# A change to a kernel

A Trainium2 kernel in raw Bass for eight cores. Each change is traced through the code before it is run; then its result is given, and at the end why.

## The inputs

From the reference program:

~~~python
kernel_name = 'mk_seq_postln_d1_jaxref_1024_7bf56a'
~~~

The reference program's inputs, by name, type and shape, before any split over the cores:

~~~text
L0_attn_h: float32 [8, 4096, 1024]
L0_attn_W_dkv: float32 [1024, 128]
L0_attn_b_dkv: float32 [128]
L0_attn_W_dq: float32 [1024, 128]
L0_attn_b_dq: float32 [128]
L0_attn_W_uk: float32 [128, 768]
L0_attn_b_uk: float32 [768]
L0_attn_W_uv: float32 [128, 1024]
L0_attn_b_uv: float32 [1024]
L0_attn_W_uq: float32 [128, 768]
L0_attn_b_uq: float32 [768]
L0_attn_W_qr: float32 [128, 256]
L0_attn_b_qr: float32 [256]
L0_attn_W_kr: float32 [1024, 256]
L0_attn_b_kr: float32 [256]
L0_attn_W_o: float32 [1024, 1024]
L0_attn_b_o: float32 [1024]
L0_ffn_kernel: float32 [1024, 1024]
L0_ffn_bias: float32 [1024]
L0_ffn_a: float32 [1024, 16]
L0_ffn_b: float32 [16, 1024]
~~~

## The kernel

This version passes the check below. Parts that the changes do not touch are left out, as marked.

~~~python
import numpy as np
import ml_dtypes
import concourse.bass as bass
import concourse.mybir as mybir
from concourse.bass_utils import run_bass_kernel_spmd
from contextlib import ExitStack
F32 = mybir.dt.float32
BF16 = mybir.dt.bfloat16
AF = mybir.ActivationFunctionType
ALU = mybir.AluOpType
AX = mybir.AxisListType
bfdt = ml_dtypes.bfloat16
D = 1024
H = 16
NP = H // 2
RANK = 16
MAGIC = 12582912.0
def _host_layout(inp, S):
    f32 = np.float32
    W_uq = np.asarray(inp["L0_attn_W_uq"], f32)
    W_uk = np.asarray(inp["L0_attn_W_uk"], f32)
    b_uq = np.asarray(inp["L0_attn_b_uq"], f32)
# ... lines 23 to 27 left out
    def cat_nope(W, b):
        Wc = np.zeros((W.shape[0], 128 * NP), f32)
        bc = np.zeros((128, NP), f32)
        for p in range(NP):
            Wc[:, 128 * p + 0:128 * p + 48] = W[:, 96 * p:96 * p + 48]
            Wc[:, 128 * p + 64:128 * p + 112] = W[:, 96 * p + 48:96 * p + 96]
            bc[0:48, p] = b[96 * p:96 * p + 48]
            bc[64:112, p] = b[96 * p + 48:96 * p + 96]
        return Wc, bc
    Wq_cat, bq_cat = cat_nope(W_uq, b_uq)
    Wk_cat, bk_cat = cat_nope(W_uk, b_uk)
    def jm(Wr, br):
        Wj = np.zeros((Wr.shape[0], 256), f32)
        bj = np.zeros((128, 2), f32)
        for h in range(16):
            for j in range(8):
                for blk in range(2):
                    Wj[:, 128 * blk + 16 * j + h] = Wr[:, 16 * h + 8 * blk + j]
                    bj[16 * j + h, blk] = br[16 * h + 8 * blk + j]
        return Wj, bj
# ... lines 48 to 80 left out
SEMS = (
    "ld_small", "ld_buv", "ld_wdkv", "ld_wdq", "ld_wkr", "ld_wk", "ld_wuv", "ld_wq", "ld_tail",
    "ld_ht0", "ld_ht1", "ld_ht2", "ld_ht3", "ld_tabk", "ld_tabq", "st_cq0", "st_cq1", "st_rk",
    "ld_krot", "ld_cq", "st_rqa", "st_rqc",
    "ld_qr0", "ld_qr1", "ld_qr2", "ld_qr3", "ld_qr4", "ld_qr5", "ld_qr6", "ld_qr7",
    "ld_rec", "st_wo", "st_wf", "ld_wj0", "ld_wj1", "st_max", "ld_max",
    "ld_wo0", "ld_wo1", "ld_wo2", "ld_wo3", "ld_wf0", "ld_wf1", "ld_wf2", "ld_wf3", "ld_wfk",
    "ld_x0", "ld_x1", "st_x0", "st_x1", "st_out0", "st_out1",
    "ld_xe0", "ld_xe1", "ld_xe2", "ld_xe3", "st_end",
    "init", "bias_in", "x1b_done", "bias_e",
    "mm_ckv", "mm_cq", "mm_kr", "mm_kn", "mm_v", "s_done", "pv_done", "mm_misc",
    "mm_oe", "tr_e", "mm_ze", "mm_fe",
    "ev_ckv", "ev_cq", "ev_kr", "ev_kn", "exp_done", "ln_act", "x1b_e", "x1t_e", "fin_e", "lnr_e",
    "rope_k", "ev_v", "rope_q", "ev_misc", "den_free", "rec_done", "nrm_done", "ln_dve",
    "wj_free", "wq1", "wqz", "wscl", "add_e", "bn_e", "mv_e", "x1_e", "z_e", "nb_e",
)
def build_program(S):
    NQT = S // 512
    NKC = S // 128
    NSP = S // 512
    NPAIR = NQT * NP
    NG = NPAIR * NKC
    TU = NP * NKC
    LAST = NQT - 1
    nc = bass.Bass("TRN2", target_bir_lowering=False)
    dr = {}
    def din(name, shape, dt=F32):
        dr[name] = nc.dram_tensor(name, list(shape), dt, kind="ExternalInput").ap()
# ... lines 109 to 133 left out
    out_d = nc.dram_tensor("out", [S, D], F32, kind="ExternalOutput").ap()
    def scratch(name, shape, dt):
        return nc.dram_tensor(name, list(shape), dt, kind="Internal").ap()
# ... lines 137 to 143 left out
    sbt = nc.alloc_sbuf_tensor
# ... lines 145 to 150 left out
    X = sbt("X", [128, 2048], F32)
# ... lines 152 to 169 left out
    bdkv_sb = sbt("bdkv_sb", [128, 1], F32)
    bdq_sb = sbt("bdq_sb", [128, 1], F32)
    bqc_sb = sbt("bqc_sb", [128, NP], F32)
    bkc_sb = sbt("bkc_sb", [128, NP], F32)
    bqr_sb = sbt("bqr_sb", [128, 2], F32)
    bkr_sb = sbt("bkr_sb", [128, 2], F32)
    eps_sb = sbt("eps_sb", [128, 1], F32)
    bns = sbt("bns", [128, 12], F32)
    mv = sbt("mv", [128, 2], F32)
    lnv = sbt("lnv", [128, 1], F32)
    rstd = sbt("rstd", [128, 1], F32)
    gmax = sbt("gmax", [128, 9], F32)
    scl = sbt("scl", [128, 3], F32)
    wjs = sbt("wjs", [128, 4 * 32], F32)
    assert nc.sbuf_bytes_remaining >= 0
    PS = nc.alloc_psum_tensor("PS", [128, 4096], F32)
    PSb = PS.ap().bitcast(BF16)
    def bank(b):
        return PS[:, 512 * b:512 * (b + 1)]
    def Xh(n, half):
        return X[:, 1024 * (n % 2) + 512 * half:1024 * (n % 2) + 512 * (half + 1)]
    def Xt(n):
        return X[:, 1024 * (n % 2):1024 * (n % 2 + 1)]
    def osb_pair(qt, p):
        o = 4096 * (qt % 2) + 512 * p
        return osb[:, o:o + 512]
    def osb_tok(qt, sub, c):
        o = 4096 * (qt % 2) + 512 * c + 128 * sub
        return osb[:, o:o + 128]
    def osb_sub(qt, sub):
        o = 4096 * (qt % 2)
        return osb[:, o:o + 4096].rearrange("p (c t) -> p c t", t=512)[
            :, :, 128 * sub:128 * (sub + 1)]
# ... lines 203 to 214 left out
    XE = [KsbF[:, 4096 + 1024 * i:4096 + 1024 * (i + 1)] for i in range(4)]
# ... lines 216 to 220 left out
    def at(tile, t, st):
        events.append((tile * 256 + t, len(events), st))
    for T in range(NQT):
        qt, nx = T - 1, T + 1
        tail, more = T > 0, nx < NQT
        seq = []
# ... lines 227 to 234 left out
        if more:
            for k in range(2):
                seq.append((106, ("qr", nx, k)))
            seq.append((112, ("qp", nx, 0)))
            seq.append((112, ("qp", nx, 1)))
        if tail:
            seq.append((114, ("tr", qt, 3)))
        if more:
            seq.append((112, ("qp", nx, 2)))
        if tail:
            for sub in range(4):
                seq.append((122, ("z", qt, sub)))
                for i in range(8):
                    seq.append((122, ("f", qt, sub, i // 4, i % 4)))
        if more:
            for p in range(3, 7):
                seq.append((32 * p + 34, ("qp", nx, p)))
        when = {}
        t = 0.0
        for lo, st in seq:
            t = max(t, lo)
            when[st] = 2 * int(t / 2 + 0.5)
            at(T, when[st], st)
            t += 2.8
        if more:
            at(T, 70.0, ("ql", nx))
            at(T, when["qr", nx, 1] + 1, ("rope", nx))
        if tail:
            ap_t = []
            for ph, kind in ((1, "o"), (2, "f")):
                for sub in range(4):
                    e = when[kind, qt, sub, 1, 3]
                    at(T, e + 2, ("la", qt, ph, sub))
                    at(T, e + 4, ("ap", qt, ph, sub))
                    ap_t.append(e + 4)
            for i in range(4):
                at(T, when["o", qt, 3, 1, i] + 0.1, ("wf", qt, i))
                at(T, when["f", qt, 3, 1, i] + 0.1, ("wo", qt, i))
            for n in range(8):
                at(T, ap_t[n - 2] + 4 if n >= 2 else 1.0 + n, ("xl", qt, 1 + n // 4, n % 4))
    for j in range(16):
        t = 16 + 7 * j if j < 8 else 96 + 10 * (j - 8)
        at(0, t, ("wj", j))
        at(0, (16 + 7 * (j - 2) if j < 10 else 96 + 10 * (j - 10)) + 2 if j >= 2 else 0.5, ("wl", j))
# ... lines 279 to 282 left out
    bg_at = {}
    misc_no = {}
    n_misc = 0
    for k in range(2):
        misc_no["qr", 0, k] = n_misc
        n_misc += 1
    for p in range(NP):
        misc_no["qp", 0, p] = n_misc
        n_misc += 1
    for tm, _, st in events:
        g = int(tm) // 256 * TU + int((tm % 256) * TU / 256)
        bg_at.setdefault(min(g, NG - 1), []).append(st)
    for g in sorted(bg_at):
        for st in bg_at[g]:
            if st[0] in ("qr", "qp", "tr", "z") or (st[0] in ("o", "f") and st[4] == 3):
                misc_no[st] = n_misc
                n_misc += 1
    def misc_of(st):
        return misc_no[st[:4] + (3,)] if st[0] in ("o", "f") else misc_no[st]
    def ln_no(qt, ph, sub):
        return 8 * qt + 4 * (ph - 1) + sub
    ep_at = {}
    for P in range(NPAIR):
        for k, off in enumerate((1, 2, 3, 4, 5, 5, 5 + max(1, NKC // 6))):
            ep_at.setdefault(min((P + 1) * NKC + off, NG), []).append((P, k))
    with ExitStack() as ctx:
        sem = {n: ctx.enter_context(nc.semaphore(n)) for n in SEMS}
        block = ctx.enter_context(nc.Block())
        ld_ht = [sem["ld_ht%d" % b] for b in range(4)]
        st_cq = (sem["st_cq0"], sem["st_cq1"])
        ld_qr = [sem["ld_qr%d" % p] for p in range(8)]
        ld_wj = (sem["ld_wj0"], sem["ld_wj1"])
        ld_wo = [sem["ld_wo%d" % c] for c in range(4)]
# ... lines 316 to 321 left out
        def _(sp):
# ... lines 323 to 326 left out
            def tables_k(s):
                if s:
                    sp.wait_ge(sem["rope_k"], 5 * s)
                sp.dma_start(out=kcos, in_=dr["cosT"][:, 512 * s:512 * (s + 1)]
                             ).then_inc(sem["ld_tabk"], 16)
                sp.dma_start(out=ksin, in_=dr["sinT"][:, 512 * s:512 * (s + 1)]
                             ).then_inc(sem["ld_tabk"], 16)
            def q_step(st):
                qt, par = st[1], st[1] % 2
                tau = 512 * qt
                if st[0] == "ql":
                    sp.wait_ge(st_cq[par], 16 * (qt // 2 + 1))
                    if qt:
                        sp.wait_ge(sem["mm_misc"], misc_no["qp", qt - 1, 7] + 1)
                        sp.wait_ge(sem["rope_q"], 5 * qt)
                    sp.dma_start(out=cq_sb[:, :], in_=cq_scr[:, tau:tau + 512]
# ... lines 343 to 347 left out
                if st[0] == "rope":
                    sp.wait_ge(sem["ev_misc"], misc_no["qr", qt, 1] + 1)
                    sp.dma_start(out=rotq_scr[128:256, 512 * par:512 * (par + 1)],
                                 in_=qrc[:, :]).then_inc(sem["st_rqc"], 16)
# ... lines 352 to 354 left out
                if st[0] == "qp":
                    p = st[2]
                    sp.wait_ge(sem["st_rqc"], 16 * (qt + 1))
                    sp.wait_ge(sem["st_rqa"], 16 * (qt + 1))
                    sp.wait_ge(sem["ev_misc"], misc_no[st] + 1)
                    for r0, hh in ((48, 2 * p), (112, 2 * p + 1)):
                        src = rotq_scr[:, 512 * par:512 * (par + 1)].rearrange(
# ... lines 362 to 367 left out
            for s in range(NSP):
                tau = 512 * s
                sp.wait_ge(sem["ev_kr"], 2 * s + 2)
                sp.dma_start(out=rotk_scr[128:256, tau:tau + 512], in_=krc
                             ).then_inc(sem["st_rk"], 16)
                sp.wait_ge(sem["ev_cq"], s + 1)
                sp.dma_start(out=cq_scr[:, tau:tau + 512], in_=cqst[s % 2]
                             ).then_inc(st_cq[s % 2], 16)
# ... lines 376 to 382 left out
                sp.wait_ge(sem["st_rk"], 32 * (s + 1))
                sp.wait_ge(sem["ev_kn"], 8 * (s + 1))
                for r0, odd in ((48, 0), (112, 1)):
                    src = rotk_scr[:, tau:tau + 512].rearrange(
# ... lines 387 to 393 left out
            def ep_step(P, k):
                if k == 5:
# ... lines 396 to 398 left out
                    for hh in range(2):
                        for q in range(2):
                            for r in range(2):
# ... lines 402 to 405 left out
                                ).then_inc(sem["ld_rec"], 16)
            def tail_step(st):
                if st[0] == "xl":
                    qt, ph, sub = st[1:]
                    n = ln_no(qt, ph, sub)
                    if n < 2:
                        sp.wait_ge(sem["wqz"], 8)
                    elif (n - 2) % 8 < 4:
                        sp.wait_ge(st_x[n % 2], 16 * (2 * ((n - 2) // 8) + (n - 2) % 4 // 2 + 1))
                        sp.wait_ge(sem["x1b_done"], 4 * ((n - 2) // 8) + (n - 2) % 4 + 1)
                    else:
                        sp.wait_ge(st_out[n % 2], 16 * (2 * ((n - 2) // 8) + (n - 2) % 4 // 2 + 1))
                    if ph == 1:
                        src = dr["h"][512 * qt + 128 * sub:512 * qt + 128 * (sub + 1), :]
                    else:
                        sp.wait_ge(st_x[sub % 2], 16 * (2 * qt + sub // 2 + 1))
                        src = x1_scr[128 * sub:128 * (sub + 1), :]
                    sp.dma_start(out=Xt(n), in_=src).then_inc(ld_x[n % 2], 16)
                if st[0] == "ap":
                    qt, ph, sub = st[1:]
                    n = ln_no(qt, ph, sub)
                    sp.wait_ge(sem["ln_dve"], 4 * n + 4)
                    if ph == 1:
                        sp.dma_start(out=x1_scr[128 * sub:128 * (sub + 1), :], in_=Xt(n)
                                     ).then_inc(st_x[n % 2], 16)
                    else:
                        sp.dma_start(out=out_d[512 * qt + 128 * sub:512 * qt + 128 * (sub + 1), :],
                                     in_=Xt(n)).then_inc(st_out[n % 2], 16)
                if st[0] == "wl":
                    j = st[1]
                    if j >= 10:
                        sp.wait_ge(sem["wqz"], j - 9)
                    elif j >= 2:
                        sp.wait_ge(sem["wj_free"], j - 1)
                    else:
                        sp.wait_ge(sem["mm_kr"], 2 * NSP)
                        sp.wait_ge(sem["mm_cq"], NSP)
                    sp.dma_start(out=Xt(j), in_=dr["W_ffn"][128 * (j % 8):128 * (j % 8 + 1), :]
                                 ).then_inc(ld_wj[j % 2], 16)
                if st[0] == "ws":
                    sp.wait_ge(sem["wscl"], 1)
                    sp.dma_start(out=max_scr[0:1, :], in_=gmax[:, 8:9]).then_inc(sem["st_max"], 16)
                    sp.wait_ge(sem["st_max"], 16)
                    sp.dma_start(out=wjs[:, :], in_=max_scr[0:1, :].partition_broadcast(128)
                                 ).then_inc(sem["ld_max"], 16)
                if st[0] == "wj" and st[1] >= 8:
                    c = st[1] - 8
                    sp.wait_ge(sem["wqz"], c + 1)
                    sp.dma_start(out=wf_p[:, 1024 * c:1024 * (c + 1)], in_=x1b[:, :]
                                 ).then_inc(sem["st_wf"], 16)
# ... lines 456 to 476 left out
            for i in range(4):
                for hf in range(2):
                    sp.wait_ge(sem["fin_e"], 2 * i + hf + 1)
                    sp.dma_start(out=out_d[512 * LAST + 128 * i:512 * LAST + 128 * (i + 1),
                                           512 * hf:512 * (hf + 1)],
# ... lines 482 to 486 left out
        def _(gp):
            gp.dma_start(out=wdkv_sb, in_=dr["W_dkv"].rearrange("(c p) n -> p c n", p=128)
                         ).then_inc(sem["ld_wdkv"], 16)
            def load_h(s):
                b = s % 4
                if s >= 4:
                    gp.wait_ge(sem["mm_cq"], s - 3)
                if s >= 2:
                    gp.wait_ge(ld_ht[(s - 2) % 4], 32 * ((s - 2) // 4 + 1))
                for k in range(2):
                    gp.dma_start(
                        out=hTb[b][:, 2048 * k:2048 * (k + 1)].rearrange("p (c t) -> p c t", t=512),
                        in_=dr["hT"][512 * k:512 * (k + 1), 512 * s:512 * (s + 1)].rearrange(
                            "(c p) t -> p c t", p=128)).then_inc(ld_ht[b], 16)
# ... lines 501 to 504 left out
            gp.dma_start(out=wdq_sb, in_=dr["W_dq"].rearrange("(c p) n -> p c n", p=128)
                         ).then_inc(sem["ld_wdq"], 16)
            gp.dma_start(out=wk_sb, in_=dr["Wk_cat"]).then_inc(sem["ld_wk"], 16)
            gp.dma_start(out=wuv_sb, in_=dr["W_uv"]).then_inc(sem["ld_wuv"], 16)
            gp.dma_start(out=buv_sb, in_=dr["b_uv"].partition_broadcast(128)
                         ).then_inc(sem["ld_buv"], 16)
            load_h(1)
            gp.dma_start(out=wq_sb[:, :], in_=dr["Wq_cat"]).then_inc(sem["ld_wq"], 16)
            gp.dma_start(out=wqr_sb[:, :], in_=dr["Wqr_jm"]).then_inc(sem["ld_wq"], 16)
            gp.memset(eps_sb[:, :], 1e-5).then_inc(sem["init"], 1)
            gp.memset(zb_sb[:, :], 0.0).then_inc(sem["init"], 1)
            gp.memset(ones_sb[:, :], 1.0).then_inc(sem["init"], 1)
            for s in range(2, NSP):
                load_h(s)
            gp.dma_start(out=a_sb[:, :].rearrange("p (c n) -> p c n", n=RANK),
                         in_=dr["a_l"].rearrange("(c p) n -> p c n", p=128)
                         ).then_inc(sem["ld_tail"], 16)
            gp.dma_start(out=bpad_sb[:, :], in_=dr["bpad"]).then_inc(sem["ld_tail"], 16)
            gp.wait_ge(sem["ld_krot"], 32 * NSP)
# ... lines 524 to 533 left out
            def tail_step(st):
                if st[0] == "xl":
                    qt, ph, sub = st[1:]
                    n = ln_no(qt, ph, sub)
                    if n == 0:
                        gp.wait_ge(sem["ld_tail"], 64)
                    gp.wait_ge(ld_x[n % 2], 16 * (n // 2 + 1))
                    gp.tensor_tensor(Xt(n), Xt(n), (bo_sb if ph == 1 else bf_sb)[:, :], op=ALU.add
                                     ).then_inc(sem["bias_in"], 1)
                if st[0] == "ap" and st[2] == 1:
                    qt, ph, sub = st[1:]
                    n = ln_no(qt, ph, sub)
                    gp.wait_ge(sem["ln_dve"], 4 * n + 4)
                    if n == 0:
                        gp.wait_ge(sem["st_wf"], 128)
                    elif sub:
                        gp.wait_ge(sem["mm_misc"], misc_no["tr", qt, sub - 1] + 1)
                    else:
                        gp.wait_ge(sem["mm_misc"], misc_no["tr", qt - 1, 3] + 1)
                    gp.tensor_copy(x1b[:, :], Xt(n)).then_inc(sem["x1b_done"], 1)
                if st[0] == "wo":
                    qt, c = st[1:]
                    if qt < 0:
                        gp.wait_ge(sem["st_wo"], 32)
                        gp.wait_ge(sem["mm_cq"], NSP)
                    else:
                        gp.wait_ge(sem["mm_misc"], misc_no["f", qt, 3, 1, 3] + 1)
                    gp.dma_start(out=wbuf[:, 2048 * c:2048 * (c + 1)],
                                 in_=wo_p[:, 2048 * c:2048 * (c + 1)]).then_inc(ld_wo[c], 16)
                if st[0] == "wf":
                    qt, c = st[1:]
                    gp.wait_ge(sem["st_wf"], 128)
                    gp.wait_ge(sem["mm_misc"], misc_no["o", qt, 3, 1, 3] + 1)
                    gp.dma_start(out=wbuf[:, 2048 * c:2048 * (c + 1)],
                                 in_=wf_p[:, 2048 * c:2048 * (c + 1)]).then_inc(ld_wf[c], 16)
            for g in range(NG):
                for st in bg_at.get(g, ()):
                    tail_step(st)
            gp.wait_ge(sem["pv_done"], NG)
            gp.memset(Vsb[:, 4096:4608], 0.0).then_inc(sem["init"], 1)
            for i in range(4):
                gp.wait_ge(ld_xe[i], 16)
                gp.wait_ge(sem["ld_tail"], 64)
                gp.tensor_tensor(XE[i], XE[i], bo_sb[:, :], op=ALU.add).then_inc(sem["bias_e"], 1)
            for i in range(4):
                gp.wait_ge(sem["x1_e"], i + 1)
                gp.tensor_tensor(XE[i], XE[i], bf_sb[:, :], op=ALU.add).then_inc(sem["bias_e"], 1)
        @block.tensor
        def _(pe):
            def q_step(st):
                qt = st[1]
                n = misc_no[st] if st[0] != "rope" else 0
                if st[0] == "qr":
# ... lines 587 to 594 left out
                    pe.matmul(bank(7), wqr_sb[:, 128 * blk:128 * (blk + 1)], cq_sb[:, :]
                              ).then_inc(sem["mm_misc"], 1)
                if st[0] == "qp":
                    p = st[2]
                    pe.wait_ge(sem["ev_misc"], n)
                    pe.matmul(bank(7), wq_sb[:, 128 * p:128 * (p + 1)], cq_sb[:, :]
                              ).then_inc(sem["mm_misc"], 1)
            for s in range(NSP):
                hT = hTb[s % 4]
# ... lines 604 to 607 left out
                else:
                    pe.wait_ge(sem["ev_ckv"], s)
                for c in range(8):
                    m = pe.matmul(bank(0), wdkv_sb[:, 128 * c:128 * (c + 1)],
# ... lines 612 to 615 left out
                else:
                    pe.wait_ge(sem["ev_kr"], 2 * s)
                for blk in range(2):
                    for c in range(8):
# ... lines 620 to 625 left out
                else:
                    pe.wait_ge(sem["ev_cq"], s)
                for c in range(8):
                    m = pe.matmul(bank(1), wdq_sb[:, 128 * c:128 * (c + 1)],
                                  hT[:, 512 * c:512 * (c + 1)], start=(c == 0), stop=(c == 7))
                m.then_inc(sem["mm_cq"], 1)
                pe.wait_ge(sem["ev_ckv"], s + 1)
                if s == 0:
                    pe.wait_ge(sem["ld_wk"], 16)
# ... lines 635 to 637 left out
                for k in range(8):
                    if 8 * s + k >= 2:
                        pe.wait_ge(sem["ev_kn"], 8 * s + k - 1)
                    pe.matmul(bank(4 + k % 2), wk_sb[:, 128 * k:128 * (k + 1)], ckv
                              ).then_inc(sem["mm_kn"], 1)
# ... lines 643 to 652 left out
            def tail_step(st):
                qt = st[1]
                if st[0] == "o":
                    sub, half, c2 = st[2:]
                    if c2 == 0:
                        pe.wait_ge(sem["ev_misc"], misc_of(st))
                    for c in (2 * c2, 2 * c2 + 1):
                        if sub == 0 and half == 0:
                            pe.wait_ge(sem["nrm_done"], NP * qt + c + 1)
                            if c % 2 == 0:
                                pe.wait_ge(ld_wo[c2], 16 * (qt + 1))
                        m = pe.matmul(bank(7), osb_tok(qt, sub, c),
                                      wbuf[:, 1024 * c + 512 * half:1024 * c + 512 * (half + 1)],
                                      start=(c == 0), stop=(c == 7))
                    if c2 == 3:
                        m.then_inc(sem["mm_misc"], 1)
                if st[0] == "tr":
                    sub = st[2]
                    pe.wait_ge(sem["ev_misc"], misc_no[st])
                    pe.wait_ge(sem["x1b_done"], 4 * qt + sub + 1)
                    for c in range(8):
                        t = pe.transpose(PSb[:, 7168 + 128 * c:7168 + 128 * (c + 1)],
                                         x1b[:, 128 * c:128 * (c + 1)], ident_sb[:, :])
                    t.then_inc(sem["mm_misc"], 1)
                if st[0] == "z":
                    sub = st[2]
                    pe.wait_ge(sem["ev_misc"], misc_no[st])
                    if qt == 0 and sub == 0:
                        pe.wait_ge(sem["ld_tail"], 64)
                    for c in range(8):
                        m = pe.matmul(PS[0:16, 3584:3712], a_sb[:, 16 * c:16 * (c + 1)],
                                      osb_tok(qt, sub, c), start=(c == 0), stop=(c == 7))
                    m.then_inc(sem["mm_misc"], 1)
                if st[0] == "f":
                    sub, half, c2 = st[2:]
                    if c2 == 0:
                        pe.wait_ge(sem["ev_misc"], misc_of(st))
                    if sub == 0 and half == 0:
                        pe.wait_ge(ld_wf[c2], 16 * (qt + 1))
                    for c in (2 * c2, 2 * c2 + 1):
                        pe.matmul(bank(7), osb_tok(qt, sub, c),
                                  wbuf[:, 1024 * c + 512 * half:1024 * c + 512 * (half + 1)],
                                  start=(c == 0), stop=False)
                    if c2 == 3:
                        pe.matmul(bank(7), zb_sb[:, :], bpad_sb[:, 512 * half:512 * (half + 1)],
                                  start=False, stop=True).then_inc(sem["mm_misc"], 1)
            def scores(g):
                qt, p, kc = g // TU, (g // NKC) % NP, g % NKC
                b0 = 1024 * (g % 2)
                if g == 0:
                    pe.wait_ge(sem["ev_ckv"], NSP)
                    pe.wait_ge(sem["ev_cq"], NSP)
                    pe.wait_ge(sem["ev_kr"], 2 * NSP)
                    pe.wait_ge(sem["ev_kn"], 8 * NSP)
                    pe.wait_ge(sem["ev_v"], 8 * NSP)
                    pe.wait_ge(sem["ld_krot"], 32 * NSP)
                if g >= 2:
                    pe.wait_ge(sem["exp_done"], g - 1)
                if kc == 0:
                    pe.wait_ge(ld_qr[p], 32 * (qt + 1))
                for hh in range(2):
                    rows = slice(64 * hh, 64 * (hh + 1))
                    k0 = S * p + 128 * kc
                    m = pe.matmul(PS[:, b0 + 512 * hh:b0 + 512 * (hh + 1)],
                                  Ksb[rows, k0:k0 + 128], Qsb[rows, 512 * p:512 * (p + 1)],
                                  tile_position=(64 * hh, 0))
                m.then_inc(sem["s_done"], 1)
            def values(g):
# ... lines 721 to 725 left out
                for u in (g, g + 1):
                    pe.wait_ge(sem["exp_done"], u + 1)
                    p0 = 1024 * (u % 4)
                    for j in range(4):
                        v0 = 1024 * (u % NKC) + 128 * p + 32 * j
                        pe.matmul(PS[32 * j:32 * (j + 1), b0:b0 + 512], Vsb[:, v0:v0 + 32],
                                  Psb[:, p0 + 512 * (j // 2):p0 + 512 * (j // 2 + 1)],
                                  start=first and u == g, stop=last and u > g)
                if g == 0:
                    pe.wait_ge(sem["init"], 3)
                if first and P:
                    pe.wait_ge(sem["den_free"], P)
                for u in (g, g + 1):
                    for j in range(4):
                        p0 = 1024 * (u % 4) + 256 * j
                        m = pe.matmul(PS[32 * j:32 * (j + 1), 3072:3328], ones_sb[:, :],
                                      Psb[:, p0:p0 + 256], start=first and u == g,
                                      stop=last and u > g)
                m.then_inc(sem["pv_done"], 2)
            for g in range(NG):
# ... lines 746 to 753 left out
            values(NG - 2)
            pe.wait_ge(sem["exp_done"], NG)
            pe.wait_ge(sem["ev_misc"], n_misc)
            for i in range(4):
# ... lines 758 to 767 left out
            def turn(i):
                pe.wait_ge(sem["x1b_e"], i + 1)
                pe.wait_ge(sem["add_e"], 2 * i + 2)
                for c in range(8):
                    t = pe.transpose(PSb[:, 2048 * i + 128 * c:2048 * i + 128 * (c + 1)],
                                     x1be[i][:, 128 * c:128 * (c + 1)], ident_sb[:, :])
                t.then_inc(sem["tr_e"], 1)
            def lora(i):
                b0 = 1024 * i + 512
                pe.wait_ge(sem["x1t_e"], i + 1)
                for c in range(8):
                    m = pe.matmul(PS[0:16, b0:b0 + 128], a_sb[:, 16 * c:16 * (c + 1)],
                                  osb_tok(LAST, i, c), start=(c == 0), stop=(c == 7))
                m.then_inc(sem["mm_ze"], 1)
# ... lines 782 to 802 left out
        def _(act):
            for s in range(NSP):
# ... lines 805 to 810 left out
                act.activation(ckv_sb[s % 2], bank(0), AF.Identity, bias=bdkv_sb[:, 0:1]
                               ).then_inc(sem["ev_ckv"], 1)
                if s:
                    act.wait_ge(sem["st_rk"], 32 * s)
                act.wait_ge(sem["mm_kr"], 2 * s + 1)
                act.activation(kra, bank(2), AF.Identity, bias=bkr_sb[:, 0:1]
                               ).then_inc(sem["ev_kr"], 1)
                act.wait_ge(sem["mm_kr"], 2 * s + 2)
                act.activation(krc, bank(3), AF.Identity, bias=bkr_sb[:, 1:2]
                               ).then_inc(sem["ev_kr"], 1)
                act.wait_ge(sem["mm_cq"], s + 1)
                if s >= 2:
                    act.wait_ge(st_cq[s % 2], 16 * (s // 2))
                act.activation(cqst[s % 2], bank(1), AF.Identity, bias=bdq_sb[:, 0:1]
                               ).then_inc(sem["ev_cq"], 1)
                for p in range(NP):
                    act.wait_ge(sem["mm_kn"], 8 * s + p + 1)
                    act.activation(Ksb[:, S * p + tau:S * p + tau + 512], bank(4 + p % 2),
                                   AF.Identity, bias=bkc_sb[:, p:p + 1]).then_inc(sem["ev_kn"], 1)
            def tail_step(st):
                if st[0] == "la":
                    n = ln_no(*st[1:])
                    act.wait_ge(sem["ln_dve"], 4 * n + 3)
                    act.activation(lnv[:, :], mv[:, 1:2], AF.Ln, bias=eps_sb[:, 0:1]
                                   ).then_inc(sem["ln_act"], 1)
                    act.wait_ge(sem["ln_act"], 2 * n + 1)
                    act.activation(rstd[:, :], lnv[:, :], AF.Exp, scale=-0.5
                                   ).then_inc(sem["ln_act"], 1)
            for g in range(NG):
                act.wait_ge(sem["s_done"], g + 1)
                if g >= 4:
                    act.wait_ge(sem["pv_done"], g - 3)
                if g == 0:
                    act.wait_ge(sem["init"], 3)
                act.activation(Psb[:, 1024 * (g % 4):1024 * (g % 4 + 1)],
                               PS[:, 1024 * (g % 2):1024 * (g % 2 + 1)],
                               AF.Exp, scale=0.125).then_inc(sem["exp_done"], 1)
                for st in bg_at.get(g, ()):
                    tail_step(st)
            cell = [wjs[:, 32 * i:32 * (i + 1)] for i in range(4)]
            def inv_std(i, ph):
                c0 = 16 * ph
                n = 4 * ph + i
                act.wait_ge(sem["mv_e"], n + 1)
                act.activation(cell[i][:, c0 + 14:c0 + 15], cell[i][:, c0 + 13:c0 + 14], AF.Ln,
                               bias=eps_sb[:, 0:1]).then_inc(sem["lnr_e"], 1)
                act.wait_ge(sem["lnr_e"], 2 * n + 1)
                act.activation(cell[i][:, c0 + 15:c0 + 16], cell[i][:, c0 + 14:c0 + 15], AF.Exp,
                               scale=-0.5).then_inc(sem["lnr_e"], 1)
            for i in range(5):
                if i < 4:
                    inv_std(i, 0)
                    act.wait_ge(sem["nb_e"], i + 1)
                    act.activation(x1be[i], XE[i], AF.Identity, bias=cell[i][:, 14:15],
                                   scale=cell[i][:, 15:16]).then_inc(sem["x1b_e"], 1)
                if i >= 1:
                    act.wait_ge(sem["tr_e"], i)
                    act.activation(osb_sub(LAST, i - 1),
                                   PSb[:, 2048 * (i - 1):2048 * (i - 1) + 1024].rearrange(
                                       "p (c t) -> p c t", t=128), AF.Copy
                                   ).then_inc(sem["x1t_e"], 1)
            for i in range(4):
                inv_std(i, 1)
                act.wait_ge(sem["nb_e"], 4 + i + 1)
                for hf in range(2):
                    act.activation(XE[i][:, 512 * hf:512 * (hf + 1)],
                                   XE[i][:, 512 * hf:512 * (hf + 1)], AF.Identity,
                                   bias=cell[i][:, 30:31], scale=cell[i][:, 31:32]
                                   ).then_inc(sem["fin_e"], 1)
        @block.vector
        def _(dve):
            def rotate(a, sw, cos, sin, name, n0):
                dve.tensor_copy(sw[0:64, :], a[64:128, :]).then_inc(sem[name], 1)
                dve.tensor_copy(sw[64:128, :], a[0:64, :]).then_inc(sem[name], 1)
                dve.wait_ge(sem[name], n0 + 2)
                dve.tensor_tensor(a, a, cos, op=ALU.mult).then_inc(sem[name], 1)
                dve.tensor_tensor(sw, sw, sin, op=ALU.mult).then_inc(sem[name], 1)
                dve.wait_ge(sem[name], n0 + 4)
                dve.tensor_tensor(a, a, sw, op=ALU.add).then_inc(sem[name], 1)
            def q_step(st):
                qt = st[1]
                if st[0] == "qr":
                    blk = st[2]
                    dve.wait_ge(sem["mm_misc"], misc_no[st] + 1)
                    if qt:
                        dve.wait_ge(sem["st_rqc" if blk else "st_rqa"], 16 * qt)
                    if qt == 0 and blk == 0:
                        dve.wait_ge(sem["ld_small"], 16 * 7)
                    dve.tensor_scalar((qrc if blk else qra)[:, :], bank(7), bqr_sb[:, blk:blk + 1],
                                      None, op0=ALU.add).then_inc(sem["ev_misc"], 1)
                if st[0] == "rope":
                    dve.wait_ge(sem["ld_tabq"], 32 * (qt + 1))
                    dve.wait_ge(sem["ev_misc"], misc_no["qr", qt, 0] + 1)
                    if qt:
                        dve.wait_ge(sem["rope_q"], 5 * qt)
                    rotate(qra[:, :], qrs[:, :], cos_sb[:, :], sin_sb[:, :], "rope_q", 5 * qt)
                if st[0] == "qp":
                    p = st[2]
                    dve.wait_ge(sem["mm_misc"], misc_no[st] + 1)
                    if qt:
                        dve.wait_ge(sem["s_done"], ((qt - 1) * NP + p + 1) * NKC)
                    dve.tensor_scalar(Qsb[:, 512 * p:512 * (p + 1)], bank(7), bqc_sb[:, p:p + 1],
                                      None, op0=ALU.add).then_inc(sem["ev_misc"], 1)
            for s in range(NSP):
                dve.wait_ge(sem["ev_kr"], 2 * s + 1)
                dve.wait_ge(sem["ld_tabk"], 32 * (s + 1))
                if s:
# ... lines 918 to 934 left out
            def ep_step(P, k):
                qt, p = P // NP, P % NP
                if k == 0:
                    dve.wait_ge(sem["pv_done"], (P + 1) * NKC)
                    if P:
                        dve.wait_ge(sem["ld_rec"], 128 * P)
                    dve.tensor_copy(rec[:, :], PS[:, 3072:3328]).then_inc(sem["den_free"], 1)
                if 1 <= k <= 4:
                    if k == 1:
                        dve.wait_ge(sem["den_free"], P + 1)
                    cols = slice(64 * (k - 1), 64 * k)
                    dve.reciprocal(rec[:, cols], rec[:, cols]).then_inc(sem["rec_done"], 1)
                if k == 6:
                    dve.wait_ge(sem["ld_rec"], 128 * (P + 1))
                    if qt >= 2 and p == 0:
                        dve.wait_ge(sem["mm_misc"], misc_no["f", qt - 2, 3, 1, 3] + 1)
                    dve.tensor_tensor(osb_pair(qt, p), bank(4 + P % 2), rbc[:, :], op=ALU.mult
                                      ).then_inc(sem["nrm_done"], 1)
            def stats(n, half):
                dve.wait_ge(sem["ln_dve"], 4 * n + half)
                dve.bn_stats(bns[:, 6 * half:6 * (half + 1)], Xh(n, half)).then_inc(sem["ln_dve"], 1)
                if half:
                    dve.wait_ge(sem["ln_dve"], 4 * n + 2)
                    dve.bn_aggr(mv[:, :], bns[:, :]).then_inc(sem["ln_dve"], 1)
            def tail_step(st):
                if st[0] in ("o", "f") and st[4] == 3:
                    qt, sub, half = st[1:4]
                    n = ln_no(qt, 1 if st[0] == "o" else 2, sub)
                    m = misc_of(st)
                    dve.wait_ge(sem["mm_misc"], m + 1)
                    dve.wait_ge(sem["bias_in"], n + 1)
                    dve.tensor_tensor(Xh(n, half), bank(7), Xh(n, half), op=ALU.add
                                      ).then_inc(sem["ev_misc"], 1)
                    dve.wait_ge(sem["ev_misc"], m + 1)
                    stats(n, half)
                if st[0] == "ap":
                    n = ln_no(*st[1:])
                    dve.wait_ge(sem["ln_act"], 2 * n + 2)
                    dve.tensor_scalar(Xt(n), Xt(n), mv[:, 0:1], rstd[:, 0:1], op0=ALU.subtract,
                                      op1=ALU.mult).then_inc(sem["ln_dve"], 1)
                if st[0] == "tr":
                    qt, sub = st[1:]
                    dve.wait_ge(sem["mm_misc"], misc_no[st] + 1)
                    dve.tensor_copy(osb_sub(qt, sub),
                                    PSb[:, 7168:8192].rearrange("p (c t) -> p c t", t=128)
                                    ).then_inc(sem["ev_misc"], 1)
                if st[0] == "z":
                    qt, sub = st[1:]
                    dve.wait_ge(sem["mm_misc"], misc_no[st] + 1)
                    if qt == 0 and sub == 0:
                        dve.wait_ge(sem["init"], 3)
                    dve.tensor_copy(zb_sb[0:16, :], PS[0:16, 3584:3712]).then_inc(sem["ev_misc"], 1)
                if st[0] == "wj":
                    j = st[1]
                    dve.wait_ge(ld_wj[j % 2], 16 * (j // 2 + 1))
                    if j < 8:
                        dve.tensor_reduce(gmax[:, j:j + 1], Xt(j), axis=AX.X, op=ALU.max,
                                          apply_absolute_value=True).then_inc(sem["wj_free"], 1)
                    if j == 7:
                        dve.wait_ge(sem["wj_free"], 8)
                        dve.tensor_reduce(gmax[:, 8:9], gmax[:, 0:8], axis=AX.X, op=ALU.max
                                          ).then_inc(sem["wscl"], 1)
                    if j >= 8:
                        dve.wait_ge(sem["wscl"], 4)
                        dve.tensor_scalar(Xt(j), Xt(j), scl[:, 2:3], MAGIC, op0=ALU.mult,
                                          op1=ALU.add).then_inc(sem["wq1"], 1)
                        dve.wait_ge(sem["wq1"], j - 7)
                        if j == 8:
                            dve.wait_ge(st_cq[0], 16 * ((NSP + 1) // 2))
                            dve.wait_ge(st_cq[1], 16 * (NSP // 2))
                        else:
                            dve.wait_ge(sem["st_wf"], 16 * (j - 8))
                        dve.tensor_scalar(x1b[:, :], Xt(j), MAGIC, scl[:, 1:2], op0=ALU.subtract,
                                          op1=ALU.mult).then_inc(sem["wqz"], 1)
                if st[0] == "ws":
                    dve.wait_ge(sem["ld_max"], 16)
                    dve.tensor_reduce(scl[:, 0:1], wjs[:, :], axis=AX.X, op=ALU.max
                                      ).then_inc(sem["wscl"], 1)
                    dve.wait_ge(sem["wscl"], 2)
                    dve.tensor_scalar(scl[:, 1:2], scl[:, 0:1], float(np.float32(1.0 / 7.0)), None,
                                      op0=ALU.mult).then_inc(sem["wscl"], 1)
                    dve.wait_ge(sem["wscl"], 3)
                    dve.reciprocal(scl[:, 2:3], scl[:, 1:2]).then_inc(sem["wscl"], 1)
# ... lines 1018 to 1025 left out
            cell = [wjs[:, 32 * i:32 * (i + 1)] for i in range(4)]
            def add_stats(i, ph):
                c0 = 16 * ph
                for half in range(2):
                    n = 8 * ph + 2 * i + half
                    hs = slice(512 * half, 512 * (half + 1))
                    dve.wait_ge(sem["mm_fe" if ph else "mm_oe"], 2 * i + half + 1)
                    dve.wait_ge(sem["bias_e"], 4 * ph + i + 1)
                    dve.tensor_tensor(XE[i][:, hs], bank(2 * i + half), XE[i][:, hs], op=ALU.add
                                      ).then_inc(sem["add_e"], 1)
                    dve.wait_ge(sem["add_e"], add_no[ph, i, half] + 1)
                    dve.bn_stats(cell[i][:, c0 + 6 * half:c0 + 6 * (half + 1)], XE[i][:, hs]
                                 ).then_inc(sem["bn_e"], 1)
                dve.wait_ge(sem["bn_e"], 2 * (4 * ph + i) + 2)
                dve.bn_aggr(cell[i][:, c0 + 12:c0 + 14], cell[i][:, c0:c0 + 12]
                            ).then_inc(sem["mv_e"], 1)
            add_no = {}
            def neg_mean(i, ph):
                c0 = 16 * ph
                n = 4 * ph + i
                dve.wait_ge(sem["lnr_e"], 2 * n + 2)
                dve.wait_ge(sem["mv_e"], n + 1)
                dve.tensor_scalar(cell[i][:, c0 + 14:c0 + 15], cell[i][:, c0 + 12:c0 + 13],
                                  cell[i][:, c0 + 15:c0 + 16], -1.0, op0=ALU.mult, op1=ALU.mult
                                  ).then_inc(sem["nb_e"], 1)
            def norm1(i):
                dve.wait_ge(sem["x1b_e"], i + 1)
                dve.tensor_scalar(XE[i], XE[i], cell[i][:, 12:13], cell[i][:, 15:16],
                                  op0=ALU.subtract, op1=ALU.mult).then_inc(sem["x1_e"], 1)
            def z_copy(i):
                dve.wait_ge(sem["mm_ze"], i + 1)
                if i == 0:
                    dve.wait_ge(sem["init"], 4)
                dve.tensor_copy(zbe[i][0:16, :], PS[0:16, 1024 * i + 512:1024 * i + 640]
                                ).then_inc(sem["z_e"], 1)
            order = [("a", 0, 0), ("b", 0, 0), ("a", 1, 0), ("n", 0), ("b", 1, 0), ("z", 0),
                     ("a", 2, 0), ("n", 1), ("b", 2, 0), ("a", 3, 0), ("n", 2), ("b", 3, 0),
                     ("z", 1), ("a", 0, 1), ("n", 3), ("b", 0, 1), ("z", 2), ("a", 1, 1), ("b", 1, 1),
                     ("z", 3), ("a", 2, 1), ("b", 2, 1), ("a", 3, 1), ("b", 3, 1)]
            n_add = 0
            for st in order:
                if st[0] == "a":
# ... lines 1068 to 1080 left out
def kernel(**inputs):
    h_all = np.asarray(inputs["L0_attn_h"], np.float32)
    B, S, _ = h_all.shape
# ... lines 1084 to 1096 left out
~~~

## The check

Each version is built for the chip and then run in the instruction-level simulator with its race detector on. The run must end, and the outputs must be finite and agree with the reference within bounds. A version can fail by a data race, a semaphore race, a deadlock, NaN or inf, wrong values, a read of memory that it has not written, or a refusal by the build. The simulator fills memory that was never written with NaN and refuses most reads of bytes that still belong to an earlier tile. The race detector takes semaphore waits and drains, with what follows from them, as order. Queue order serves between TensorE's matmuls and transposes, except in the row-tile case below; on another engine it does not order a compute instruction's write after an earlier compute instruction's read, whatever the distance. It also counts as data races, when nothing orders them, two engines on one PSUM bank and 32-partition quadrant, reads included; two matmuls from different row tiles of one tiling mode into one bank and quadrant; and two Pool instructions in which different Q7 cores both read or both write the same 16 partitions, the cores being counted from each operand's start partition. A wait on an engine's compute instruction covers its earlier compute instructions. Most reads of SBUF or PSUM bytes last written under another tensor's name are refused, padding included.

## Change 1, to the kernel above

~~~diff
--- before.py
+++ after.py
@@ -90,7 +90,7 @@
     "init", "bias_in", "x1b_done", "bias_e",
     "mm_ckv", "mm_cq", "mm_kr", "mm_kn", "mm_v", "s_done", "pv_done", "mm_misc",
     "mm_oe", "tr_e", "mm_ze", "mm_fe",
-    "ev_ckv", "ev_cq", "ev_kr", "ev_kn", "exp_done", "ln_act", "x1b_e", "x1t_e", "fin_e", "lnr_e",
+    "ev_ckv", "ev_cq", "ev_kr", "ev_kn", "exp_done", "ln_rstd", "x1b_e", "x1t_e", "fin_e", "lnr_e",
     "rope_k", "ev_v", "rope_q", "ev_misc", "den_free", "rec_done", "nrm_done", "ln_dve",
     "wj_free", "wq1", "wqz", "wscl", "add_e", "bn_e", "mv_e", "x1_e", "z_e", "nb_e",
 )
@@ -176,7 +176,6 @@
     eps_sb = sbt("eps_sb", [128, 1], F32)
     bns = sbt("bns", [128, 12], F32)
     mv = sbt("mv", [128, 2], F32)
-    lnv = sbt("lnv", [128, 1], F32)
     rstd = sbt("rstd", [128, 1], F32)
     gmax = sbt("gmax", [128, 9], F32)
     scl = sbt("scl", [128, 3], F32)
@@ -244,8 +243,9 @@
         if tail:
             for sub in range(4):
                 seq.append((122, ("z", qt, sub)))
-                for i in range(8):
-                    seq.append((122, ("f", qt, sub, i // 4, i % 4)))
+                for half in range(2):
+                    for i in range(5):
+                        seq.append((122, ("f", qt, sub, half, i)))
         if more:
             for p in range(3, 7):
                 seq.append((32 * p + 34, ("qp", nx, p)))
@@ -261,9 +261,9 @@
             at(T, when["qr", nx, 1] + 1, ("rope", nx))
         if tail:
             ap_t = []
-            for ph, kind in ((1, "o"), (2, "f")):
+            for ph, kind, i in ((1, "o", 3), (2, "f", 4)):
                 for sub in range(4):
-                    e = when[kind, qt, sub, 1, 3]
+                    e = when[kind, qt, sub, 1, i]
                     at(T, e + 2, ("la", qt, ph, sub))
                     at(T, e + 4, ("ap", qt, ph, sub))
                     ap_t.append(e + 4)
@@ -294,16 +294,17 @@
         bg_at.setdefault(min(g, NG - 1), []).append(st)
     for g in sorted(bg_at):
         for st in bg_at[g]:
-            if st[0] in ("qr", "qp", "tr", "z") or (st[0] in ("o", "f") and st[4] == 3):
+            if st[0] in ("qr", "qp", "tr", "z") or (st[0], st[-1]) in (("o", 3), ("f", 4)):
                 misc_no[st] = n_misc
                 n_misc += 1
     def misc_of(st):
-        return misc_no[st[:4] + (3,)] if st[0] in ("o", "f") else misc_no[st]
+        last = {"o": 3, "f": 4}
+        return misc_no[st[:4] + (last[st[0]],)] if st[0] in last else misc_no[st]
     def ln_no(qt, ph, sub):
         return 8 * qt + 4 * (ph - 1) + sub
     ep_at = {}
     for P in range(NPAIR):
-        for k, off in enumerate((1, 2, 3, 4, 5, 5, 5 + max(1, NKC // 6))):
+        for k, off in enumerate((1, 2, 3, 4, 5, 5, 5 + max(1, NKC // 4))):
             ep_at.setdefault(min((P + 1) * NKC + off, NG), []).append((P, k))
     with ExitStack() as ctx:
         sem = {n: ctx.enter_context(nc.semaphore(n)) for n in SEMS}
@@ -540,6 +541,11 @@
                     gp.wait_ge(ld_x[n % 2], 16 * (n // 2 + 1))
                     gp.tensor_tensor(Xt(n), Xt(n), (bo_sb if ph == 1 else bf_sb)[:, :], op=ALU.add
                                      ).then_inc(sem["bias_in"], 1)
+                if st[0] == "la":
+                    n = ln_no(*st[1:])
+                    gp.wait_ge(sem["ln_dve"], 4 * n + 3)
+                    gp.tensor_scalar(rstd[:, :], mv[:, 1:2], 1e-5, -0.5, op0=ALU.add, op1=ALU.pow
+                                     ).then_inc(sem["ln_rstd"], 1)
                 if st[0] == "ap" and st[2] == 1:
                     qt, ph, sub = st[1:]
                     n = ln_no(qt, ph, sub)
@@ -557,7 +563,7 @@
                         gp.wait_ge(sem["st_wo"], 32)
                         gp.wait_ge(sem["mm_cq"], NSP)
                     else:
-                        gp.wait_ge(sem["mm_misc"], misc_no["f", qt, 3, 1, 3] + 1)
+                        gp.wait_ge(sem["mm_misc"], misc_no["f", qt, 3, 1, 4] + 1)
                     gp.dma_start(out=wbuf[:, 2048 * c:2048 * (c + 1)],
                                  in_=wo_p[:, 2048 * c:2048 * (c + 1)]).then_inc(ld_wo[c], 16)
                 if st[0] == "wf":
@@ -687,13 +693,13 @@
                     sub, half, c2 = st[2:]
                     if c2 == 0:
                         pe.wait_ge(sem["ev_misc"], misc_of(st))
-                    if sub == 0 and half == 0:
+                    if sub == 0 and half == 0 and c2 < 4:
                         pe.wait_ge(ld_wf[c2], 16 * (qt + 1))
-                    for c in (2 * c2, 2 * c2 + 1):
+                    for c in range(2 * c2, min(8, 2 * c2 + 2)):
                         pe.matmul(bank(7), osb_tok(qt, sub, c),
                                   wbuf[:, 1024 * c + 512 * half:1024 * c + 512 * (half + 1)],
                                   start=(c == 0), stop=False)
-                    if c2 == 3:
+                    if c2 == 4:
                         pe.matmul(bank(7), zb_sb[:, :], bpad_sb[:, 512 * half:512 * (half + 1)],
                                   start=False, stop=True).then_inc(sem["mm_misc"], 1)
             def scores(g):
@@ -827,15 +833,6 @@
                     act.wait_ge(sem["mm_kn"], 8 * s + p + 1)
                     act.activation(Ksb[:, S * p + tau:S * p + tau + 512], bank(4 + p % 2),
                                    AF.Identity, bias=bkc_sb[:, p:p + 1]).then_inc(sem["ev_kn"], 1)
-            def tail_step(st):
-                if st[0] == "la":
-                    n = ln_no(*st[1:])
-                    act.wait_ge(sem["ln_dve"], 4 * n + 3)
-                    act.activation(lnv[:, :], mv[:, 1:2], AF.Ln, bias=eps_sb[:, 0:1]
-                                   ).then_inc(sem["ln_act"], 1)
-                    act.wait_ge(sem["ln_act"], 2 * n + 1)
-                    act.activation(rstd[:, :], lnv[:, :], AF.Exp, scale=-0.5
-                                   ).then_inc(sem["ln_act"], 1)
             for g in range(NG):
                 act.wait_ge(sem["s_done"], g + 1)
                 if g >= 4:
@@ -845,8 +842,6 @@
                 act.activation(Psb[:, 1024 * (g % 4):1024 * (g % 4 + 1)],
                                PS[:, 1024 * (g % 2):1024 * (g % 2 + 1)],
                                AF.Exp, scale=0.125).then_inc(sem["exp_done"], 1)
-                for st in bg_at.get(g, ()):
-                    tail_step(st)
             cell = [wjs[:, 32 * i:32 * (i + 1)] for i in range(4)]
             def inv_std(i, ph):
                 c0 = 16 * ph
@@ -947,7 +942,7 @@
                 if k == 6:
                     dve.wait_ge(sem["ld_rec"], 128 * (P + 1))
                     if qt >= 2 and p == 0:
-                        dve.wait_ge(sem["mm_misc"], misc_no["f", qt - 2, 3, 1, 3] + 1)
+                        dve.wait_ge(sem["mm_misc"], misc_no["f", qt - 2, 3, 1, 4] + 1)
                     dve.tensor_tensor(osb_pair(qt, p), bank(4 + P % 2), rbc[:, :], op=ALU.mult
                                       ).then_inc(sem["nrm_done"], 1)
             def stats(n, half):
@@ -957,7 +952,7 @@
                     dve.wait_ge(sem["ln_dve"], 4 * n + 2)
                     dve.bn_aggr(mv[:, :], bns[:, :]).then_inc(sem["ln_dve"], 1)
             def tail_step(st):
-                if st[0] in ("o", "f") and st[4] == 3:
+                if (st[0], st[-1]) in (("o", 3), ("f", 4)):
                     qt, sub, half = st[1:4]
                     n = ln_no(qt, 1 if st[0] == "o" else 2, sub)
                     m = misc_of(st)
@@ -969,7 +964,7 @@
                     stats(n, half)
                 if st[0] == "ap":
                     n = ln_no(*st[1:])
-                    dve.wait_ge(sem["ln_act"], 2 * n + 2)
+                    dve.wait_ge(sem["ln_rstd"], n + 1)
                     dve.tensor_scalar(Xt(n), Xt(n), mv[:, 0:1], rstd[:, 0:1], op0=ALU.subtract,
                                       op1=ALU.mult).then_inc(sem["ln_dve"], 1)
                 if st[0] == "tr":
~~~

### Trace

1. Hunks in order.
 - SEMS: `ln_act` is replaced by `ln_rstd`.
 - Allocation: `lnv` is removed.
 - Schedule: each f half has 5 steps instead of 4, so f steps per tile go from 32 to 40.
 - `la`, `ap` and x-load times take their anchor from index 4 for f.
 - `misc_no` and `misc_of`: the counted f step is index 4.
 - `ep_at`: the last offset goes from `NKC // 6` to `NKC // 4`.
 - Pool: new `la` branch, reads `mv`, writes `rstd`, increments `ln_rstd`.
 - Pool `wo`: waits for the f step with index 4.
 - PE f: the `zb_sb` matmul into bank 7 moves to c2 == 4.
 - ACT: `tail_step` and its call are removed.
 - DVE: `ep_step` wait key, the f filter, and the `ap` wait on `ln_rstd`.

2. Is every f key renamed? The counted tuples are now ("o", ..., 3) and ("f", ..., 4). Pool `wo` uses `misc_no["f", qt, 3, 1, 4]`, DVE `ep_step` uses `misc_no["f", qt - 2, 3, 1, 4]`, and `misc_of` picks 4 through `last`. The `wf` loads and the Pool wait for "o" keep 3, which is still correct for o. The tuples ("z", qt, sub) and ("tr", qt, sub) may end in 3, but the new filter checks st[0] too. No printed line keeps an old key.

3. PE f by hand, sub 0, half 0. c2 = 0 gives c = 0, 1, with `start` at c = 0. c2 = 3 gives c = 6, 7 and no increment. c2 = 4 gives `range(8, 8)`, which is empty; then the `zb_sb` matmul with `stop=True` increments `mm_misc` once. `ld_wf[c2]` has four entries and is guarded by `c2 < 4`. One increment per half matches one number per half. The sum is unchanged.

4. Can another matmul enter bank 7 during the longer chain? Steps in `seq` are at least 2.8 apart and `when` rounds to even times, so each has its own later slot. The five f steps are adjacent in `seq`, so no misc step falls between them unless one tile overruns into the next. Scores use banks 0 to 3, values banks 4 and 5, and denominators bank 6.

5. Does the tile overrun 256? The start time of the o steps is left out. From the printed floor of 106: qr 106 and 108.8, qp 112 and 114.8, tr 117.6, qp 120.4, z 123.2. Four subs of 11 steps take 123.2, so the last f is at 243.6 (slot 244), `la` at 246, `ap` at 248. The remaining qp steps begin at 246.4 and end at 254.8 (slot 254). The next tile's x loads at 257 and 258 come after `ap` at 248. On these floors the tile closes below 256. A later hidden o start would push the qp steps over the edge first; those are single matmuls with their own numbers, and their Q tile is needed only from p = 3 on.

6. Does the `zb_sb` operand arrive in time? The c2 = 0 step waits `ev_misc >= misc_of(st)`. For half 0 that includes the z copy numbered just before it. The next z copy waits for z's own `mm_misc`, issued after the f matmul, and the Trainium skill's TensorE page says that matmuls complete in program order. No early overwrite.

7. The new Pool `la`: is `mv` ready, and may `rstd` be overwritten? For n = 0 Pool waits `ln_dve >= 3`: bn_stats, bn_stats, bn_aggr. DVE `ap` waits `ln_rstd >= 1`, then takes `ln_dve` to 4. For n = 1 Pool waits 7; the first bn_stats of n = 1 waits 4, so the read of `rstd` by `ap` 0 has ended before Pool writes again. For n = 9, Pool waits 39 and DVE waits `ln_rstd >= 10`; value 36 came from `ap` 8. DVE rewrites `mv` for n+1 only after `ap` n, which waited on Pool's read of `mv`. Both directions are closed.

8. Do the semaphore counts hold? `ln_rstd` has one incrementer, Pool, in n order, with each `la` ordered after the previous through `ln_dve`. The wait value n + 1 is exact.

9. Is the operand legal? Pool reads and writes SBUF [128, 1] fp32, with immediates 1e-5 and -0.5, no PSUM. It computes (var + 1e-5)^-0.5, equal to exp(-0.5 ln(var + eps)). Variance is nonnegative, so no NaN from the base. The Trainium skill does not say which ALU operations Pool has; no printed line refuses `pow`.

10. Pool is in order and now blocks on `la` in phase 2 as well. Could a Pool step needed by that same `la` stand behind it? `la` n needs DVE's final add, which needs `bias_in >= n + 1` from x load n. That is at `ap_t[n-2] + 4`, that is e(n-2) + 8. In f, e(n-1) is about 30.8 after e(n-2), so x load n precedes `la` n-1. x load 4 is at e(2) + 8, before sub 3 ends. No inversion.

11. Pool `wo` at sub 3, half 1, i = 0 (+0.1) blocks until the f step of index 4. Does PE need Pool in between? That half waits on DVE for half 0, whose `bias_in` 8 came from x load 7, at e(5) + 8. DVE's earlier `ap` 6 needs `la` 6, at e(6) + 2, while f 3,1,0 is about 19.6 after e(6)'s step. Pool has already issued it. `la` 7 follows `wo`, and PE does not wait for it there.

12. Removed ACT waits: `ln_dve` and `ln_act` only. The exp waits on `s_done` and `pv_done` remain. `eps_sb` is still used in `inv_std`, and its `init` wait stays. No printed reader of `lnv` or `ln_act` remains.

13. Offset `NKC // 4`: normalisation of pair 7 is now at 5 + NKC // 4 steps into the next tile. With 4096 rows NKC = 32: offset 13, time 13, formerly 10. With 2048, NKC = 16: offset 9, time 18, formerly 14. PE's o step c2 = 3 of sub 0 waits for `nrm_done` of pair 7, and DVE's counted o step stands in the same queue. If that step came before the normalisation, both would stop. It is at o start + 8.4. The start is left out. Thirty-five o and tr steps take 98, which against the floor of 106 points to a start near 8, so about slot 16: safe for 4096, not for 2048. The four hT buffers, with waits at `s >= 4`, and the swap of `wbuf` through DRAM point to the larger S. The printed lines do not close it wholly.

14. The same normalisation against bank reuse: pair P + 2 first writes that bank 2 * NKC steps after P starts its own end, and `rec` for P + 1 comes NKC later; 13 is below 32. The osb overwrite for qt >= 2 waits on an f step of the previous tile, issued long before.

15. Weighing: counts, keys and both directions of `rstd` close. The riskiest new access is Pool's write of `rstd`, closed by `gp.wait_ge(sem["ln_dve"], 4 * n + 3)`. The residue is a deadlock from the later normalisation, should the hidden o start be too early, and Pool's acceptance of `pow`. The forecast is a pass.

Verdict before the run: it passes the check (chance of passing: 76 in 100).

### Result

The version was refused by the build.

~~~text
AssertionError: tensor_scalar on nc.gpsimd: op0=add and op1=pow must each be one of bypass, add, subtract, mult, max, min, is_equal, is_gt, is_ge, is_le, is_lt, the Pool engine's TENSOR_SCALAR op set (neuron-cc: NCC_IXCG966 "Instruction engine check failed (Pool)"; a bit-vector op pair is a Vector-engine-only form there, NCC_IBIR766). not_equal and the bit-vector ops run on nc.vector.tensor_scalar; divide, pow, mod and abs_max on neither engine's tensor_scalar
  line 1080, in kernel: nc = build_program(S)
  line 487, in build_program: @block.gpsimd
  line 577, in _: tail_step(st)
  line 547, in tail_step: gp.tensor_scalar(rstd[:, :], mv[:, 1:2], 1e-5, -0.5, op0=ALU.add, op1=ALU.pow
~~~

## Trying a fix

The message says that `tensor_scalar` on `nc.gpsimd` was built with op0=add and op1=pow, while Pool's TENSOR_SCALAR set ends at the comparisons; it adds that pow is on neither engine's `tensor_scalar`. The line is change 1's Pool `la` branch, `1e-5, -0.5, op0=ALU.add, op1=ALU.pow`. `add` is in the set, so `pow` alone is refused. It is the only printed `pow`. A repair has to supply (var + eps)^-0.5 elsewhere. Moving the same line to DVE would be refused too. ACT can form it as Exp(-0.5 * Ln(var + eps)), as `inv_std` does. Ln can write `rstd` and Exp rewrite it in place, so `lnv` stays removed. The in-place pair needs a wait between, hence two counts of `ln_rstd`, and DVE's `ap` must wait for 2 * n + 2.

~~~diff
--- before.py
+++ after.py
@@ -542,9 +542,4 @@
                     gp.tensor_tensor(Xt(n), Xt(n), (bo_sb if ph == 1 else bf_sb)[:, :], op=ALU.add
                                      ).then_inc(sem["bias_in"], 1)
-                if st[0] == "la":
-                    n = ln_no(*st[1:])
-                    gp.wait_ge(sem["ln_dve"], 4 * n + 3)
-                    gp.tensor_scalar(rstd[:, :], mv[:, 1:2], 1e-5, -0.5, op0=ALU.add, op1=ALU.pow
-                                     ).then_inc(sem["ln_rstd"], 1)
                 if st[0] == "ap" and st[2] == 1:
                     qt, ph, sub = st[1:]
@@ -834,4 +829,13 @@
                     act.activation(Ksb[:, S * p + tau:S * p + tau + 512], bank(4 + p % 2),
                                    AF.Identity, bias=bkc_sb[:, p:p + 1]).then_inc(sem["ev_kn"], 1)
+            def tail_step(st):
+                if st[0] == "la":
+                    n = ln_no(*st[1:])
+                    act.wait_ge(sem["ln_dve"], 4 * n + 3)
+                    act.activation(rstd[:, :], mv[:, 1:2], AF.Ln, bias=eps_sb[:, 0:1]
+                                   ).then_inc(sem["ln_rstd"], 1)
+                    act.wait_ge(sem["ln_rstd"], 2 * n + 1)
+                    act.activation(rstd[:, :], rstd[:, :], AF.Exp, scale=-0.5
+                                   ).then_inc(sem["ln_rstd"], 1)
             for g in range(NG):
                 act.wait_ge(sem["s_done"], g + 1)
@@ -843,4 +847,6 @@
                                PS[:, 1024 * (g % 2):1024 * (g % 2 + 1)],
                                AF.Exp, scale=0.125).then_inc(sem["exp_done"], 1)
+                for st in bg_at.get(g, ()):
+                    tail_step(st)
             cell = [wjs[:, 32 * i:32 * (i + 1)] for i in range(4)]
             def inv_std(i, ph):
@@ -965,5 +971,5 @@
                 if st[0] == "ap":
                     n = ln_no(*st[1:])
-                    dve.wait_ge(sem["ln_rstd"], n + 1)
+                    dve.wait_ge(sem["ln_rstd"], 2 * n + 2)
                     dve.tensor_scalar(Xt(n), Xt(n), mv[:, 0:1], rstd[:, 0:1], op0=ALU.subtract,
                                       op1=ALU.mult).then_inc(sem["ln_dve"], 1)
~~~

No `pow` remains. For n + 1, ACT waits `ln_dve` 4 * n + 7, which follows `ap` n at 4 * n + 4, so Ln cannot overwrite a `rstd` still being read. `eps_sb` is covered by the `init` wait at g == 0. ACT may now hold an exp behind `la`, but `la` still stands two time units after its f step. The refusal hid the rest: five-step f chains and the `NKC // 4` offset, whose safety rests on left-out start times. A pass is likely. Chance of passing: 80 in 100.

The patched version passed the check.

The run confirms that the build accepts the Ln and Exp pair and that `5 + max(1, NKC // 4)` and the five-step f chain pass at the size run; it was not run on a chip, and no hunk was tested alone. The patch cures the fault but gives up the move to Pool. The cause's "elsewhere" is too narrow: the message rules on `tensor_scalar`, not on other Pool forms.

## Why change 1 failed

An instruction form takes only the operations that its engine has for it; here the build's own message states the set. Before the change the value came from two ACT activations, `AF.Ln` and then `AF.Exp`, so no ALU power operation was needed. The assertion is raised while the first `la` step is emitted, before any semaphore, schedule or value is examined.

On a chip. The build refuses this version, so no program exists and nothing reaches a chip.

The trace in hindsight. Step 9 went wrong. It wrote that "no printed line refuses `pow`" and went on without a rule that allowed it. It checked memory, shape, dtype and the formula, but not whether Pool's `tensor_scalar` takes the operation. The printed kernel gave a warning: every other printed Pool arithmetic instruction is a `tensor_tensor` add, `pow` occurs nowhere in it, and the inverse standard deviation was obtained by `AF.Ln` followed by `AF.Exp`. That shows only that the form was untested there; the operation set is in the message.

Step 15 named Pool's acceptance of `pow` as a residue beside a doubtful deadlock, but still forecast a pass.

Step 13 left that deadlock over `5 + max(1, NKC // 4)` open, and the build stopped before it could be tested. The patched version keeps this offset and passed, so it does not deadlock there at the size run. The pass does not show what would happen at another S.

Step 14 miscounts if its 2 * NKC is taken from the end of pair P, though its conclusion stands. Pair P ends at (P + 1) * NKC and pair P + 2 begins at (P + 2) * NKC, so its first write to the shared bank comes about NKC steps after P's end; for NKC = 32, 13 is still below 32.

To carry over. When a change moves arithmetic to another engine or gives an instruction a new operation, check each `op0` and `op1` against the operation set of that instruction on that engine. An operation that no printed instruction of that form uses, such as `ALU.pow` in Pool's `tensor_scalar`, stays an open build risk.
